# A change to a kernel

A Trainium2 kernel in Tile for eight cores. Each change is traced through the code before it is run; then its result is given, and at the end why.

## The inputs

From the reference program:

~~~python
kernel_name = 'mk_conv_attn_hybrid_d2_conv_nhwc256_r4_6891e7'
~~~

The reference program's inputs, by name, type and shape, before any split over the cores:

~~~text
x: bfloat16 [32, 16, 16, 64]
L0_conv_w_q: bfloat16 [1, 1, 64, 256]
L0_conv_w_k: bfloat16 [1, 1, 64, 256]
L0_conv_w_v: bfloat16 [1, 1, 64, 256]
L0_conv_w_local: bfloat16 [3, 3, 256, 256]
L0_conv_b_local: bfloat16 [256]
L0_conv_w_out: bfloat16 [1, 1, 256, 64]
L0_conv_b_out: bfloat16 [64]
L1_attn_gamma: bfloat16 [64]
L1_attn_beta: bfloat16 [64]
L1_attn_Wq: bfloat16 [64, 256]
L1_attn_Wk: bfloat16 [64, 256]
L1_attn_Wv: bfloat16 [64, 256]
L1_attn_Wg: bfloat16 [64, 256]
L1_attn_bg: bfloat16 [256]
L1_attn_Wo: bfloat16 [256, 64]
L1_attn_bo: bfloat16 [64]
L1_ffn_router_w: bfloat16 [8, 64]
L1_ffn_w1: bfloat16 [8, 682, 64]
L1_ffn_w2: bfloat16 [8, 64, 682]
L1_ffn_w3: bfloat16 [8, 682, 64]
~~~

## The kernel

This version passes the check below. Parts that the changes do not touch are left out, as marked.

~~~python
import concourse.bass as bass
import concourse.tile as tile
from concourse import mybir
from concourse.masks import make_identity
ALL8 = ("core_a", "core_b", "hbm")
GROUPS = [list(range(8))]
F32 = mybir.dt.float32
BF = mybir.dt.bfloat16
U32 = mybir.dt.uint32
I32 = mybir.dt.int32
U16 = mybir.dt.uint16
ACT = mybir.ActivationFunctionType
OP = mybir.AluOpType
AX = mybir.AxisListType
NE, H = 8, 682
NT = 23
NSL = 24 * 128
RND = 12582912.0
# ... lines 19 to 24 stand in the diff
    shape[axis] = n
    return a.to_broadcast(shape)
def kernel(tc, ins, outs):
    nc = tc.nc
    ins = {k: v[tuple(slice(None) for _ in v.shape)] for k, v in ins.items()}
    with tc.sbuf_pool(name="const", bufs=1) as cp, tc.sbuf_pool(name="work", bufs=1) as wp:
        _body(tc, nc, ins, outs, cp, wp)
def _body(tc, nc, ins, outs, cp, wp):
    V, S, G, T = nc.vector, nc.scalar, nc.gpsimd, nc.tensor
    ident = cp.tile([128, 128], BF, name="ident")
    G.memset(ident[:], 0.0)
    idi = G.affine_select(out=ident[:], in_=ident[:], pattern=[[-1, 128]], compare_op=OP.not_equal, fill=1.0, base=0, channel_multiplier=1)
    X = wp.tile([128, 8, 64], BF, name="X")
    nc.sync.dma_start(out=X[:].rearrange("p i c -> p (i c)"),
                      in_=ins["x"].rearrange("b h w c -> (b h w c)").rearrange("(p f) -> p f", p=128))
    wqk = cp.tile([64, 2, 256], BF, name="wqk")
    nc.sync.dma_start(out=wqk[:, 0, :], in_=ins["L0_conv_w_q"].rearrange("a b c d -> (a b c) d"))
    nc.sync.dma_start(out=wqk[:, 1, :], in_=ins["L0_conv_w_k"].rearrange("a b c d -> (a b c) d"))
    wv = cp.tile([128, 256], BF, name="wv")
    for hh in range(2):
        nc.sync.dma_start(out=wv[hh * 64:hh * 64 + 64, :], in_=ins["L0_conv_w_v"].rearrange("a b c d -> (a b c) d"))
    S.preload_act_table_set("natural_log_exp_and_others")
    wout = cp.tile([128, 2, 64], BF, name="wout")
    nc.sync.dma_start(out=wout[:], in_=ins["L0_conv_w_out"].rearrange("a b (k p) d -> p (a b k) d", p=128))
    wloc = cp.tile([128, 9, 2, 256], BF, name="wloc")
    nc.sync.dma_start(out=wloc[:], in_=ins["L0_conv_w_local"].rearrange("a b (k p) d -> p (a b) k d", p=128))
    bloc = cp.tile([128, 2], BF, name="bloc")
    vecs = cp.tile([128, 8], BF, name="vecs")
    rows = cp.tile([1, 2, 64], BF, name="rows")
    with nc.allow_non_contiguous_dma(reason="small vectors"):
        nc.sync.dma_start(out=bloc[:], in_=ins["L0_conv_b_local"].rearrange("(k p) -> p k", p=128))
    nc.sync.dma_start(out=rows[:, 0, :], in_=ins["L0_conv_b_out"].rearrange("(o p) -> o p", o=1))
    nc.sync.dma_start(out=rows[:, 1, :], in_=ins["L1_attn_bo"].rearrange("(o p) -> o p", o=1))
    with nc.allow_non_contiguous_dma(reason="small vectors"):
        for hh in range(2):
            sl = slice(hh * 64, hh * 64 + 64)
            nc.sync.dma_start(out=vecs[sl, 0:1], in_=ins["L1_attn_gamma"].rearrange("(p o) -> p o", o=1))
            nc.sync.dma_start(out=vecs[sl, 1:2], in_=ins["L1_attn_beta"].rearrange("(p o) -> p o", o=1))
        nc.sync.dma_start(out=vecs[:, 2:4], in_=ins["L1_attn_bg"].rearrange("(k p) -> p k", p=128))
    w1s = cp.tile([128, 4, 256], BF, name="w1s")
    for hh in range(2):
        for j, nm in enumerate(("Wq", "Wk", "Wv", "Wg")):
            if (nm == "Wk" and hh == 0) or (nm == "Wq" and hh == 1) or (nm == "Wv" and hh == 1) or (nm == "Wg" and hh == 0):
                continue
            nc.sync.dma_start(out=w1s[hh * 64:hh * 64 + 64, j, :], in_=ins["L1_attn_" + nm])
    wo = cp.tile([128, 2, 64], BF, name="wo")
    nc.sync.dma_start(out=wo[:], in_=ins["L1_attn_Wo"].rearrange("(k p) d -> p k d", p=128))
    rw = cp.tile([8, 64], BF, name="rw")
    nc.sync.dma_start(out=rw[:], in_=ins["L1_ffn_router_w"])
    w13 = cp.tile([128, 8, 6, 2, 64], BF, name="w13")
    for e in range(NE):
        for j, nm in enumerate(("w1", "w3")):
            src = ins["L1_ffn_" + nm]
            nc.sync.dma_start(out=w13[:, e, 0:5, j, :], in_=src[e, 0:640, :].rearrange("(k p) c -> p k c", p=128))
    for j, nm in enumerate(("w1", "w3")):
        nc.sync.dma_start(out=w13[0:42, :, 5, j, :], in_=ins["L1_ffn_" + nm][:, 640:682, :].rearrange("e p c -> p e c"))
    w2n = cp.tile([128, 4, H], BF, name="w2n")
    nc.sync.dma_start(out=w2n[:], in_=ins["L1_ffn_w2"].rearrange("(q t) c h -> (t c) q h", t=2))
    pair = cp.tile([128, 64, 2], F32, name="pair")
    V.tensor_copy(out=pair[:], in_=bcast(ident[:].rearrange("p (a t) -> p a t", t=2)[:, :, 0], 2, 2))
    pair2 = cp.tile([128, 64, 2], F32, name="pair2")
    V.tensor_copy(out=pair2[:], in_=bcast(ident[:].rearrange("p (a t) -> p a t", t=2)[:, :, 1], 2, 2))
    V.tensor_tensor(out=pair[:], in0=pair[:], in1=pair2[:], op=OP.add)
    V.tensor_scalar(out=pair[:], in0=pair[:], scalar1=0.5, scalar2=None, op0=OP.mult)
    pairm = pair[:].rearrange("p a t -> p (a t)")
    sel = cp.tile([128, 8, 64], BF, name="sel")
    seli = V.tensor_tensor(out=sel[:], in0=bcast(ident[:, 0:8], 2, 64), in1=bcast(ident[:, 64:72], 2, 64), op=OP.add)
    eps_gn = cp.tile([128, 4], F32, name="eps_gn")
# ... lines 93 to 95 left out
    with tc.issue_after(seli.ins):
        for j in range(2):
            nm = wp.tile([128, 128], BF, name=f"nm{j}")
            V.memset(nm[:], 0.0)
            nms.append(nm)
    VB = wp.tile([128, 16, 4, 2, 33], BF, name="VB")
    pads = wp.tile([128, 4, 18, 18], BF, name="pads")
    cT = wp.tile([128, 8, 4, 16, 2], BF, name="cT")
    WE = cp.tile([128, 2, 3, 64], BF, name="WE")
    with tc.issue_after(idi.ins):
        G.memset(pads[:], 0.0)
        G.memset(VB[0:64, :, :, 1, :], 0.0)
        G.memset(VB[64:128, :, :, 0, :], 0.0)
        G.memset(VB[0:64, :, :, 0, 32:33], 1.0)
        G.memset(VB[64:128, :, :, 1, 32:33], 1.0)
        G.memset(cT[64:128], 0.0)
        padi = G.memset(WE[64:128, 1], 0.0)
    def rsqrt(out, in_, bias, scale, tmp):
        S.activation(out=tmp, in_=in_, func=ACT.Ln, bias=bias, scale=scale)
        S.activation(out=out, in_=tmp, func=ACT.Exp, scale=-0.5)
# ... lines 116 to 121 stand in the diff
                T.transpose(out=xT[u:u + 64, i * 128:(i + 1) * 128], in_=X[:, i, :], identity=ident[:])
        xTv = xT[:].rearrange("p (i b s) -> p i b s", i=8, b=4)
        st = wp.tile([128, 4, 6], F32, name="st")
        mv = wp.tile([128, 4, 2], F32, name="mv")
        for b in range(4):
            V.bn_stats(out=st[:, b, :], in_=xTv[:, :, b, :])
        for b in range(4):
            V.bn_aggr(out=mv[:, b, :], in_=st[:, b, :])
        me = wp.tile([128, 2, 4], F32, name="me")
        V.tensor_copy(out=me[:, 0, :], in_=mv[:, :, 0])
        V.tensor_tensor(out=me[:, 1, :], in0=mv[:, :, 0], in1=mv[:, :, 0], op=OP.mult)
        V.tensor_tensor(out=me[:, 1, :], in0=me[:, 1, :], in1=mv[:, :, 1], op=OP.add)
        gps = bank()
        T.matmul(out=gps[:, 0:8], lhsT=pairm, rhs=me[:].rearrange("p a b -> p (a b)"), start=True, stop=True)
        gm = wp.tile([128, 8], F32, name="gm")
        V.tensor_copy(out=gm[:], in_=gps[:, 0:8])
        gv = wp.tile([128, 4], F32, name="gv")
        V.tensor_tensor(out=gv[:], in0=gm[:, 0:4], in1=gm[:, 0:4], op=OP.mult)
        V.tensor_tensor(out=gv[:], in0=gm[:, 4:8], in1=gv[:], op=OP.subtract)
        V.tensor_scalar(out=gv[:], in0=gv[:], scalar1=0.0, scalar2=None, op0=OP.max)
# ... lines 142 to 144 left out
        nb = wp.tile([128, 4], F32, name="nb")
        V.scalar_tensor_tensor(out=nb[:], in0=gm[:, 0:4], scalar=-1.0, in1=rs[:], op0=OP.mult, op1=OP.mult)
        xin = xT[:].rearrange("p (i b y x) -> p b x y i", i=8, b=4, x=2)
        xw = wp.tile([128, 4, 2, 16, 8], BF, name="xw")
        for b in range(4):
            if b % 2 == 0:
                V.tensor_scalar(out=xw[:, b], in0=xin[:, b], scalar1=rs[:, b:b + 1], scalar2=nb[:, b:b + 1], op0=OP.mult, op1=OP.add)
            else:
                S.activation(out=xw[:, b], in_=xin[:, b], func=ACT.Identity, scale=rs[:, b:b + 1], bias=nb[:, b:b + 1])
        for b in range(4):
            for (r, y0) in ((slice(0, 64), 1), (slice(64, 128), 0)):
                G.tensor_copy(out=pads[r, b, y0:y0 + 16, 1:17].rearrange("p y (w x) -> p w y x", w=2), in_=xw[r, b])
        wT = cp.tile([32, 2, 8, 64], BF, name="wT")
        wTp = bank(BF)
        for j in range(2):
            for h in range(8):
                T.transpose(out=wTp[0:32, (j * 8 + h) * 64:(j * 8 + h) * 64 + 64], in_=wqk[:, j, h * 32:h * 32 + 32],
                            identity=ident[0:64, 0:64])
        S.copy(out=wT[:].rearrange("p a b c -> p (a b c)"), in_=wTp[0:32, :])
        Ap = bank()
        for h in range(8):
            r = slice((h // 4) * 64, (h // 4) * 64 + 64)
            T.matmul(out=Ap[r, (h % 4) * 64:(h % 4) * 64 + 64], lhsT=wT[:, 1, h, :], rhs=wT[:, 0, h, :], start=True, stop=True)
        A = cp.tile([128, 256], BF, name="A")
        S.copy(out=A[:], in_=Ap[:, 0:256])
        wvT = cp.tile([128, 2, 64], BF, name="wvT")
        wvp = bank(BF)
        for kh in range(2):
            T.transpose(out=wvp[:, kh * 64:kh * 64 + 64], in_=wv[0:64, kh * 128:kh * 128 + 128], identity=ident[0:64, 0:64])
        S.copy(out=wvT[:].rearrange("p a b -> p (a b)"), in_=wvp[:, 0:128])
        GT = cp.tile([128, 9, 2, 64], BF, name="GT")
        for t0 in (0, 4, 8):
            n = min(4, 9 - t0)
            gp = bank()
# ... lines 179 to 184 left out
            S.copy(out=GT[:, t0:t0 + n].rearrange("p a b c -> p (a b c)"), in_=gp[:, 0:n * 128])
        wep = bank()
# ... lines 187 to 193 left out
        S.copy(out=WE[0:64].rearrange("p a b c -> p (a b c)"), in_=wep[0:64, 0:384])
        S.copy(out=WE[64:128, 0].rearrange("p b c -> p (b c)"), in_=wep[64:128, 0:192])
# ... lines 196 to 198 left out
        for kh in range(2):
            T.matmul(out=bp[:, 0:64], lhsT=bloc[:, kh:kh + 1].to_broadcast([128, 128]), rhs=wout[:, kh, :], start=(kh == 0), stop=False)
        T.matmul(out=bp[:, 0:64], lhsT=ones[:], rhs=rows[:, 0, :], start=False, stop=True)
        T.matmul(out=bp[:, 64:128], lhsT=ones[:], rhs=rows[:, 1, :], start=True, stop=True)
        bias = cp.tile([128, 2, 64], F32, name="bias")
        S.copy(out=bias[:].rearrange("p a b -> p (a b)"), in_=bp[:, 0:128])
# ... lines 205 to 221 left out
        def keys(b):
# ... lines 223 to 229 left out
            for hp in range(2):
                dst = kp[:, hp * 2:hp * 2 + 2].rearrange("p a w y -> p (a w y)")
# ... lines 232 to 248 left out
        def scores(b):
            kp = st8[b]["kp"]
            D = [pp.tile([128, 512], F32, name="D", tag="D", bufs=4) for _ in range(2)]
# ... lines 252 to 263 left out
        def exps(b):
            D, nm = st8[b]["D"], st8[b]["nm"]
# ... lines 266 to 268 left out
            S.copy(out=nmT[:], in_=nmp[:, 0:128])
            P = ap.tile([128, 8, 2, 64], BF, name="P")
            for h2 in range(2):
                r = slice(h2 * 64, h2 * 64 + 64)
                T.matmul(out=D[h2][:], lhsT=nmT[r], rhs=sel[r].rearrange("p a b -> p (a b)"), start=False, stop=True, skip_group_check=True)
            for h2 in range(2):
                S.activation(out=P[:, :, h2, :], in_=D[h2][:].rearrange("p (q j) -> p q j", j=64), func=ACT.Exp, scale=SC)
            st8[b]["P"] = P
        def flip(b):
            P = st8[b]["P"]
            PTp = bank(BF)
            for q in range(8):
                T.transpose(out=PTp[:, q * 128:q * 128 + 128], in_=P[:, q].rearrange("p a b -> p (a b)"), identity=ident[:])
# ... lines 282 to 284 left out
        def values(b):
            PT = st8[b]["PT"]
            st8[b]["on"] = []
            for wx in range(2):
                O = bank()
# ... lines 290 to 294 left out
                R = ap.tile([128, 8], F32, name="R", bufs=4)
                V.reciprocal(out=R[:], in_=Ov[:, :, 32])
                on = ap.tile([128, 8, 32], BF, name="on", bufs=4)
                V.tensor_tensor(out=on[:], in0=Ov[:, :, 0:32], in1=bcast(R[:], 2, 32), op=OP.mult)
                st8[b]["on"].append(on)
        def merge(b):
            otp = bank(BF)
            for wx in range(2):
                for kh in range(2):
                    T.transpose(out=otp[:, kh * 256 + wx * 128:kh * 256 + wx * 128 + 128],
                                in_=st8[b]["on"][wx][:, kh * 4:kh * 4 + 4].rearrange("p a b -> p (a b)"), identity=ident[:])
            for kh in range(2):
                S.copy(out=OT[:, kh, :, b].rearrange("p x y w -> p w y x"),
                       in_=otp[:, kh * 256:kh * 256 + 256].rearrange("p (w y x) -> p w y x", w=2, y=16))
        with tc.sbuf_pool(name="att", bufs=2) as ap:
# ... lines 310 to 326 left out
                    conv(tau - 2)
        x1p = bank()
        for i in range(8):
            T.matmul(out=x1p[:, i * 64:i * 64 + 64], lhsT=cT[:, i].rearrange("p b y w -> p (b y w)"), rhs=ident[:, 0:64], start=True, stop=False)
            for kh in range(2):
                T.matmul(out=x1p[:, i * 64:i * 64 + 64], lhsT=OT[:, kh, i].rearrange("p b y w -> p (b y w)"), rhs=wout[:, kh, :],
                         start=False, stop=(kh == 1))
        x1 = wp.tile([128, 512], BF, name="x1")
        V.tensor_tensor(out=x1[:], in0=x1p[:], in1=xb[:].rearrange("p a b -> p (a b)"), op=OP.add)
        with tc.issue_after(xbi.ins):
            F16 = mybir.dt.float16
            onesq = cp.tile([128, 128], BF, name="onesq")
            G.memset(onesq[:], 1.0)
            tri = cp.tile([128, 128], BF, name="tri")
# ... lines 341 to 359 stand in the diff
                V.tensor_copy(out=rep[:, g, :].rearrange("p (l t) -> p l t", t=32),
                              in_=bcast(ident[:, g * 32:g * 32 + 32], 1, 4))
            bd = wp.tile([128, 8, 4, 32], BF, name="bd")
            G.memset(bd[:], 0.0)
            fX = wp.tile([128, 3, 1024], BF, name="fX")
            G.memset(fX[:, 0, :], 0.0)
            G.memset(fX[:, 2, :], 0.0)
            WA = cp.tile([128, 8, 384 + H], BF, name="WA")
            G.memset(WA[:, :, 320:384], 0.0)
            vecf = cp.tile([128, 8], F32, name="vecf")
            V.tensor_copy(out=vecf[:, 0:4], in_=vecs[:, 0:4])
            V.tensor_scalar(out=vecf[:, 2:4], in0=vecf[:, 2:4], scalar1=0.5, scalar2=None, op0=OP.mult)
            V.tensor_scalar(out=wo[:], in0=wo[:], scalar1=0.5, scalar2=None, op0=OP.mult)
        def up_weights(es):
            for e in es:
                ps = pp.tile([128, 1024], BF, name="wps", tag="wps", bufs=1)
                for k, (o, n) in enumerate(CH):
                    T.transpose(out=ps[:, o:o + n], in_=w13[0:n, e, k].rearrange("p a b -> p (a b)"), identity=ident[0:n, 0:n])
                S.copy(out=WA[:, e, 384:384 + H], in_=ps[:, 0:H])
        def down_weights(ks):
            for k in ks:
                o, n = CH[k]
                ps = pp.tile([128, 1024], BF, name="wps", tag="wps", bufs=1)
                for q in range(4):
                    T.transpose(out=ps[0:n, q * 128:q * 128 + 128], in_=w2n[:, q, o:o + n], identity=ident[:])
                S.copy(out=WA[0:n, :, k * 64:k * 64 + 64], in_=ps[0:n, 0:512].rearrange("p (e c) -> p e c", c=64))
        t = wp.tile([128, 8, 64], BF, name="t")
        tf = t[:].rearrange("p a b -> p (a b)")
        with tc.collective(replica_groups=GROUPS, shared_outs=[tf], sems=1) as cc:
            (recv,) = cc.sems
            inc = cc.remote_dma_broadcast_einops(tf, x1[:], remote_sem=recv, rearrange="R (b S l) f -> S (l R b) f",
                                                 sizes={"b": 4, "l": 4})
            cc.wait_inc(recv, inc, acquire=[tf])
        def layernorm(src, out, scale, bias, tag):
            st = wp.tile([128, 8, 6], F32, name="lst" + tag)
            for i in range(8):
                V.bn_stats(out=st[:, i, :], in_=src[:, i, :])
# ... lines 397 to 414 stand in the diff
        G.tensor_tensor(out=tb[:], in0=t[:], in1=bcast(bias[:, 1, :], 1, 8), op=OP.add)
        mT = wp.tile([128, 8, 4, 32], BF, name="mT")
        mTf = mT[:].rearrange("p a b c -> p (a b c)")
        mp = bank(BF)
# ... lines 419 to 431 stand in the diff
                        T.matmul(out=ps[g * 32:g * 32 + 32, hh * 256:hh * 256 + 256], lhsT=w1s[r, j, h * 32:h * 32 + 32],
                                 rhs=mT[r, :, g, :], start=True, stop=True, tile_position=(j * 64, g * 32))
                dst = qk[j][:, hp * 2:hp * 2 + 2].rearrange("p a b -> p (a b)")
                if j == 0:
                    V.tensor_copy(out=dst, in_=ps[:])
                else:
                    S.copy(out=dst, in_=ps[:])
        lg = bank()
        for kh in range(2):
            for i in range(8):
                for h4 in range(4):
                    h = kh * 4 + h4
# ... lines 444 to 458 stand in the diff
        gt = wp.tile([128, 2, 1024], BF, name="gt")
        for kh in range(2):
            for n in range(2):
# ... lines 462 to 500 stand in the diff
                        h = kh * 4 + h4
                        T.matmul(out=ps[h4 * 32:h4 * 32 + 32, ii * 128:ii * 128 + 128], lhsT=vt[:, i, h * 32:h * 32 + 32],
# ... lines 503 to 532 stand in the diff
        idx = wp.tile([128, 8, 8], U32, name="idx")
        for i in range(8):
            V.max(out=srt[:, i, :], in_=rl[:, i, :])
# ... lines 536 to 541 stand in the diff
        with tc.issue_after(zei.ins):
            S.preload_act_table_set("silu_and_others")
        zs = wp.tile([128, 8], F32, name="zs")
        V.tensor_reduce(out=zs[:], in_=ze[:], axis=AX.X, op=OP.add)
        z2 = wp.tile([128, 8], F32, name="z2")
        V.tensor_tensor(out=z2[:], in0=ze[:, :, 0], in1=ze[:, :, 1], op=OP.add)
        V.scalar_tensor_tensor(out=z2[:], in0=zs[:], scalar=1e-9, in1=z2[:], op0=OP.mult, op1=OP.add)
# ... lines 549 to 614 stand in the diff
    GCH = [(0, 3), (3, 6), (9, 6), (15, 6), (21, 2)]
    LAG = 3
    wbs = []
    for j in range(NB):
        wb = wp.tile([128, 1152], BF, name=f"wb{j}")
        G.memset(wb[:, 384 + H:], 0.0)
# ... lines 621 to 627 stand in the diff
        def load(t):
            wb = wbs[t % NB]
            r = nc.sync.value_load(eti[0:1, t:t + 1], min_val=0, max_val=7)
            nc.sync.dma_start(out=wb[:, 0:384 + H], in_=WA[:, bass.ds(r, 1), :].rearrange("p o f -> p (o f)"))
        for t in range(NB):
            load(t)
        def prep(t):
            for c, (t0, n) in enumerate(GCH):
                if t == t0:
                    m = n * 128 + (2 if n == 2 else 0)
                    G.indirect_copy(xs[c][:, 0:m], fT, idxd[:, t0 * 8:t0 * 8 + (m + 15) // 16], i_know_this_is_slow=True)
                if t0 <= t < t0 + n:
                    xsl[t] = xs[c][:, (t - t0) * 128:(t - t0) * 128 + 128]
        chunks = [(t, k) for t in range(NT) for k in range(6)]
        units = [chunks[j:j + 4] for j in range(0, len(chunks), 4)]
        ys = {q: pp.tile([128, 512], F32, name="y" + q, tag="y" + q, bufs=1) for q in "ab"}
        hhs = {}
        def up(u):
            h1 = pp.tile([128, 512], F32, name="h1", tag="h1", bufs=2)
            h3 = pp.tile([128, 512], F32, name="h3", tag="h3", bufs=4)
            for j, (t, k) in enumerate(units[u]):
# ... lines 649 to 657 left out
            S.activation(out=sg[:, 0:n], in_=h1[:, 0:n], func=ACT.Silu)
            hh = fpool.tile([128, 512], BF, name="hh", bufs=6)
            V.tensor_tensor(out=hh[:, 0:n], in0=sg[:, 0:n], in1=h3[:, 0:n], op=OP.mult)
            hhs[u] = hh
        def down(u):
            for j, (t, k) in enumerate(units[u]):
                cs = slice((t % 8) * 64, (t % 8) * 64 + 64)
# ... lines 665 to 671 left out
                if k == 5 and (t % 2 == 1 or t == NT - 1):
                    t0 = t - t % 2
                    n = (t - t0 + 1) * 64
                    yc = fpool.tile([128, 128], F32, name="yc")
                    cs = slice((t0 % 8) * 64, (t0 % 8) * 64 + n)
                    S.copy(out=yc[:, 0:n], in_=ys["a"][:, cs])
                    yo = fpool.tile([128, 128], BF, name="yo", bufs=6)
                    V.tensor_tensor(out=yo[:, 0:n], in0=yc[:, 0:n], in1=ys["b"][:, cs], op=OP.add)
                    for q in range(t0, t + 1):
                        sc = G.indirect_dma_start(out=Y2[:, :], out_offset=bass.IndirectOffsetOnAxis(ap=dst[:, q:q + 1], axis=0),
                                                  in_=yo[:, (q - t0) * 64:(q - t0) * 64 + 64], in_offset=None,
                                                  bounds_check=2047, oob_is_err=False)
                        for o in scs:
                            tc.declare_no_dep(sc.ins, o, reason="slots write rows of their own")
                        scs.append(sc.ins)
        for u in range(len(units) + LAG):
            if u < len(units):
# ... lines 689 to 709 stand in the diff
~~~

## The check

Each version is built for the chip and then run in the instruction-level simulator with its race detector on. The run must end, and the outputs must be finite and agree with the reference within bounds. A version can fail by a data race, a semaphore race, a deadlock, NaN or inf, wrong values, a read of memory that it has not written, or a refusal by the build. The simulator fills memory that was never written with NaN and refuses most reads of bytes that still belong to an earlier tile. Tile gives a tile its slot at its first write; tiles of one tag take their slots in the order in which the code first writes them, while other ready work may be reordered; a deadlock over slots is found when the kernel is built.

## Change 1, to the kernel above

~~~diff
--- before.py
+++ after.py
@@ -19,6 +19,7 @@
 CH = [(0, 128), (128, 128), (256, 128), (384, 128), (512, 128), (640, 42)]
 def input_shard_spec():
     return {"x": (ALL8, None, None, None)}
+NOSYNC = mybir.DependencyInfo(mybir.DependencyClass.NoSync, mybir.DependencyReason.DATA)
 def bcast(ap, axis, n):
     a = ap.unsqueeze(axis)
     shape = list(a.shape)
@@ -116,6 +117,8 @@
     with tc.psum_pool(name="psA", bufs=4) as pp:
         def bank(dt=F32):
             return pp.tile([128, 512 if dt == F32 else 1024], dt, name="ps", tag="ps", bufs=3)
+        def bankD():
+            return pp.tile([128, 512], F32, name="D", tag="D", bufs=4)
         xT = bank(BF)
         for i in range(8):
             for u in (0, 64):
@@ -341,19 +344,17 @@
             G.affine_select(out=tri[:], in_=onesq[:], pattern=[[1, 128]], compare_op=OP.is_gt, fill=0.0, base=0, channel_multiplier=-1)
             mask8 = cp.tile([128, 8], F32, name="mask8")
             V.tensor_reduce(out=mask8[:], in_=ident[:].rearrange("p (b a) -> p b a", a=16), axis=AX.X, op=OP.add)
-            rep16 = cp.tile([16, 8, 16], F16, name="rep16")
-            V.tensor_copy(out=rep16[:], in_=bcast(ident[0:16, 0:16], 1, 8))
+            rep16 = cp.tile([128, 8, 16], F16, name="rep16")
+            V.tensor_reduce(out=rep16[:, 0, :], in_=ident[:].rearrange("p (g a) -> p a g", a=32)[:, 0:16], axis=AX.X, op=OP.max)
+            V.tensor_copy(out=rep16[:, 1:8, :], in_=bcast(rep16[:, 0, :], 1, 7))
+            ntok = cp.tile([128, 2, 8], F32, name="ntok")
             iot = cp.tile([128, NSL // 16], F32, name="iot")
             G.iota(iot[:], pattern=[[1, NSL // 16]], base=0, channel_multiplier=0, allow_small_or_imprecise_dtypes=True)
             ioth = cp.tile([128, NSL // 16], F16, name="ioth")
             V.tensor_copy(out=ioth[:], in_=iot[:])
             tokid = cp.tile([128, 2, 8], F32, name="tokid")
             G.iota(tokid[:], pattern=[[1024, 2], [1, 8]], base=1, channel_multiplier=8, allow_small_or_imprecise_dtypes=True)
-            iota128 = cp.tile([128, 8], F32, name="iota128")
-            V.tensor_scalar(out=iota128[:], in0=iot[:, 0:8], scalar1=128.0, scalar2=None, op0=OP.mult)
-            cexc = cp.tile([128, 8, 8], F32, name="cexc")
-            V.tensor_tensor(out=cexc[:], in0=bcast(iota128[:], 2, 8), in1=bcast(iota128[:], 1, 8), op=OP.is_gt)
-            V.tensor_scalar(out=cexc[:], in0=cexc[:], scalar1=128.0, scalar2=None, op0=OP.mult)
+            V.tensor_scalar(out=ntok[:], in0=tokid[:], scalar1=-1.0, scalar2=None, op0=OP.mult)
             iota = iot[:, 0:8]
             rep = cp.tile([128, 4, 128], BF, name="rep")
             for g in range(4):
@@ -397,18 +398,22 @@
             mean = wp.tile([128, 8], F32, name="lmean" + tag)
             var = wp.tile([128, 8], F32, name="lvar" + tag)
             d = wp.tile([128, 8], F32, name="ld" + tag)
-            V.tensor_tensor(out=mean[:], in0=st[:, :, 1], in1=st[:, :, 4], op=OP.add)
             V.tensor_tensor(out=d[:], in0=st[:, :, 1], in1=st[:, :, 4], op=OP.subtract)
             V.tensor_tensor(out=var[:], in0=st[:, :, 2], in1=st[:, :, 5], op=OP.add)
             V.tensor_tensor(out=d[:], in0=d[:], in1=d[:], op=OP.mult)
             V.scalar_tensor_tensor(out=var[:], in0=d[:], scalar=16.0, in1=var[:], op0=OP.mult, op1=OP.add)
-            V.tensor_scalar(out=mean[:], in0=mean[:], scalar1=0.5, scalar2=None, op0=OP.mult)
             r = wp.tile([128, 8], F32, name="lr" + tag)
             tmp = wp.tile([128, 8], F32, name="lt" + tag)
             rsqrt(r[:], var[:], bias, scale / 64.0, tmp[:])
+            V.tensor_tensor(out=mean[:], in0=st[:, :, 1], in1=st[:, :, 4], op=OP.add)
+            nb = wp.tile([128, 8], F32, name="lnb" + tag)
+            V.scalar_tensor_tensor(out=nb[:], in0=mean[:], scalar=-0.5, in1=r[:], op0=OP.mult, op1=OP.mult)
             for i in range(8):
-                V.tensor_scalar(out=out[:, i, :], in0=src[:, i, :], scalar1=mean[:, i:i + 1], scalar2=r[:, i:i + 1],
-                                op0=OP.subtract, op1=OP.mult)
+                if i % 2 == 0:
+                    V.tensor_scalar(out=out[:, i, :], in0=src[:, i, :], scalar1=r[:, i:i + 1], scalar2=nb[:, i:i + 1],
+                                    op0=OP.mult, op1=OP.add)
+                else:
+                    S.activation(out=out[:, i, :], in_=src[:, i, :], func=ACT.Identity, scale=r[:, i:i + 1], bias=nb[:, i:i + 1])
         mh = wp.tile([128, 8, 64], BF, name="mh")
         layernorm(t, mh, 1.0 + 1e-5, eps_gn[:, 1:2], "1")
         tb = wp.tile([128, 8, 64], F32, name="tb")
@@ -419,13 +424,13 @@
         for i in range(8):
             for u in (0, 64):
                 T.transpose(out=mp[u:u + 64, i * 128:i * 128 + 128], in_=mh[:, i, :], identity=ident[:])
-        for hh in range(2):
-            V.tensor_scalar(out=mTf[:, hh * 512:hh * 512 + 512], in0=mp[:, hh * 512:hh * 512 + 512], scalar1=vecf[:, 0:1], scalar2=vecf[:, 1:2], op0=OP.mult, op1=OP.add)
+        V.tensor_scalar(out=mTf[:, 0:512], in0=mp[:, 0:512], scalar1=vecf[:, 0:1], scalar2=vecf[:, 1:2], op0=OP.mult, op1=OP.add)
+        S.activation(out=mTf[:, 512:1024], in_=mp[:, 512:1024], func=ACT.Identity, scale=vecf[:, 0:1], bias=vecf[:, 1:2])
         qk = [wp.tile([128, 8, 256], BF, name="q1"), wp.tile([128, 8, 256], BF, name="k1")]
         for hp in range(4):
             for j in range(2):
                 r = slice(j * 64, j * 64 + 64)
-                ps = bank()
+                ps = bank() if j == 0 else bankD()
                 for hh in range(2):
                     h = hp * 2 + hh
                     for g in range(4):
@@ -444,15 +449,44 @@
                     T.matmul(out=lg[h4 * 32:h4 * 32 + 32, kh * 32:kh * 32 + 32], lhsT=qk[0][:, h, i * 32:i * 32 + 32],
                              rhs=qk[1][:, h, i * 32:i * 32 + 32], start=(i == 0), stop=(i == 7))
         lgs = wp.tile([128, 64], F32, name="lgs")
-        V.tensor_copy(out=lgs[:], in_=lg[:, 0:64])
+        V.tensor_scalar(out=lgs[:], in0=lg[:, 0:64], scalar1=(32 * 256) ** -0.5, scalar2=None, op0=OP.mult)
         lga = wp.tile([128, 8, 64], F32, name="lga")
         with tc.collective(replica_groups=GROUPS, shared_outs=[lga[:]], sems=1) as cc:
             (recv,) = cc.sems
             inc = cc.remote_dma_broadcast_einops(lga[:], lgs[:], remote_sem=recv, repeat="R p f -> S p R f")
             cc.wait_inc(recv, inc, acquire=[lga[:]])
+        ls = wp.tile([128, 64], F32, name="ls")
+        V.tensor_reduce(out=ls[:], in_=lga[:].rearrange("p r f -> p f r"), axis=AX.X, op=OP.add)
+        lsv = ls[:].rearrange("p (a t) -> p a t", t=32)
+        lm = wp.tile([128, 2], F32, name="lm")
+        V.tensor_reduce(out=lm[:], in_=lsv, axis=AX.X, op=OP.max, negate=True)
+        lz = wp.tile([128, 2], F32, name="lz")
+        le = wp.tile([128, 2, 32], F32, name="le")
+        for a in range(2):
+            expi = S.activation(out=le[:, a, :], in_=lsv[:, a, :], func=ACT.Exp, bias=lm[:, a:a + 1], accum_out=lz[:, a:a + 1])
+        V.reciprocal(out=lz[:], in_=lz[:])
+        at = wp.tile([128, 64], BF, name="at")
+        V.tensor_tensor(out=at[:].rearrange("p (a t) -> p a t", t=32), in0=le[:], in1=bcast(lz[:], 2, 32), op=OP.mult)
+        atT = wp.tile([128, 64], BF, name="atT")
+        V.transpose(out=atT[:], in_=at[:])
+        rp = bank()
+        for g in range(4):
+            T.matmul(out=rp[:, g * 64:g * 64 + 64], lhsT=rep[:, g, :], rhs=atT[:], start=True, stop=True)
+        rpv = rp[:, 0:256].rearrange("p (g k s) -> p k g s", g=4, k=2)
+        bdv = bd[:].rearrange("p (k g) l s -> p k g l s", k=2)
+        bdc = []
+        for g in range(4):
+            r = slice(g * 32, g * 32 + 32)
+            if g % 2 == 0:
+                c = V.tensor_copy(out=bdv[r, :, :, g, :], in_=rpv[r])
+            else:
+                c = S.copy(out=bdv[r, :, :, g, :], in_=rpv[r])
+            for o in bdc:
+                tc.declare_no_dep(c.ins, o, reason="each copy has partitions of its own")
+            bdc.append(c.ins)
         vt = wp.tile([128, 8, 256], BF, name="vt")
         for ip in range(4):
-            ps = bank()
+            ps = bankD()
             for j in range(2):
                 T.matmul(out=ps[:, j * 256:j * 256 + 256], lhsT=mTf[0:64, (2 * ip + j) * 128:(2 * ip + j) * 128 + 128], rhs=w1s[0:64, 2, :], start=True, stop=True)
             V.tensor_copy(out=vt[:, 2 * ip:2 * ip + 2].rearrange("p a b -> p (a b)"), in_=ps[:])
@@ -462,39 +496,13 @@
                 ps = bank()
                 T.matmul(out=ps[:], lhsT=w1s[64:128, 3, kh * 128:kh * 128 + 128], rhs=mTf[64:128, n * 512:n * 512 + 512], start=True, stop=True)
                 tanhi = S.activation(out=gt[:, kh, n * 512:n * 512 + 512], in_=ps[:], func=ACT.Tanh, scale=0.5, bias=vecf[:, 2 + kh:3 + kh])
-        SC1 = (32 * 256) ** -0.5
-        ls = wp.tile([128, 64], F32, name="ls")
-        V.tensor_reduce(out=ls[:], in_=lga[:].rearrange("p r f -> p f r"), axis=AX.X, op=OP.add)
-        lsv = ls[:].rearrange("p (a t) -> p a t", t=32)
-        lm = wp.tile([128, 2], F32, name="lm")
-        V.tensor_reduce(out=lm[:], in_=lsv, axis=AX.X, op=OP.max)
-        V.tensor_tensor(out=lsv, in0=lsv, in1=bcast(lm[:], 2, 32), op=OP.subtract)
-        with tc.issue_after(tanhi.ins):
-            expi = S.activation(out=ls[:], in_=ls[:], func=ACT.Exp, scale=SC1)
-        with tc.issue_after(expi.ins):
-            S.preload_act_table_set("natural_log_exp_and_others")
-        lz = wp.tile([128, 2], F32, name="lz")
-        V.tensor_reduce(out=lz[:], in_=lsv, axis=AX.X, op=OP.add)
-        V.reciprocal(out=lz[:], in_=lz[:])
-        at = wp.tile([128, 64], BF, name="at")
-        V.tensor_tensor(out=at[:].rearrange("p (a t) -> p a t", t=32), in0=lsv, in1=bcast(lz[:], 2, 32), op=OP.mult)
-        atT = wp.tile([128, 64], BF, name="atT")
-        V.transpose(out=atT[:], in_=at[:])
-        rp = bank()
-        for g in range(4):
-            T.matmul(out=rp[:, g * 64:g * 64 + 64], lhsT=rep[:, g, :], rhs=atT[:], start=True, stop=True)
-        rpv = rp[:, 0:256].rearrange("p (g k s) -> p k g s", g=4, k=2)
-        bdv = bd[:].rearrange("p (k g) l s -> p k g l s", k=2)
-        for g in range(4):
-            r = slice(g * 32, g * 32 + 32)
-            if g % 2 == 0:
-                V.tensor_copy(out=bdv[r, :, :, g, :], in_=rpv[r])
-            else:
-                S.copy(out=bdv[r, :, :, g, :], in_=rpv[r])
+        pre = S.preload_act_table_set("natural_log_exp_and_others")
+        for o in (tanhi, expi):
+            tc.add_manual_dep(pre.ins, o.ins.name, NOSYNC, reason="the table serves what follows")
         og = wp.tile([128, 2, 1024], BF, name="og")
         for n in range(2):
             for kh in range(2):
-                ps = bank()
+                ps = bankD()
                 for ii in range(4):
                     i = n * 4 + ii
                     for h4 in range(4):
@@ -503,30 +511,35 @@
                                  rhs=bd[:, h].rearrange("p a b -> p (a b)"), start=True, stop=True)
                 V.scalar_tensor_tensor(out=og[:, kh, n * 512:n * 512 + 512], in0=gt[:, kh, n * 512:n * 512 + 512], scalar=1.0,
                                        in1=ps[:], op0=OP.add, op1=OP.mult)
-        x2p = bank()
-        for i in range(8):
-            for kh in range(2):
-                T.matmul(out=x2p[:, i * 64:i * 64 + 64], lhsT=og[:, kh, i * 128:i * 128 + 128], rhs=wo[:, kh, :], start=(kh == 0), stop=(kh == 1))
         x2 = wp.tile([128, 8, 64], F32, name="x2")
-        V.tensor_tensor(out=x2[:].rearrange("p a b -> p (a b)"), in0=x2p[:], in1=tb[:].rearrange("p a b -> p (a b)"), op=OP.add)
+        for n in range(2):
+            x2p = bank()
+            for i in range(n * 4, n * 4 + 4):
+                for kh in range(2):
+                    T.matmul(out=x2p[:, (i % 4) * 64:(i % 4) * 64 + 64], lhsT=og[:, kh, i * 128:i * 128 + 128], rhs=wo[:, kh, :], start=(kh == 0), stop=(kh == 1))
+            V.tensor_tensor(out=x2[:, n * 4:n * 4 + 4].rearrange("p a b -> p (a b)"), in0=x2p[:, 0:256],
+                            in1=tb[:, n * 4:n * 4 + 4].rearrange("p a b -> p (a b)"), op=OP.add)
         fh = wp.tile([128, 8, 64], BF, name="fh")
         layernorm(x2, fh, 1.0, eps_gn[:, 0:1], "2")
-        fT = fX[:, 1, :]
+        fXf = fX[:].rearrange("p a b -> p (a b)")
+        fT = fXf[:, 1024:2048]
         fp = bank(BF)
         for i in range(8):
             for u in (0, 64):
                 T.transpose(out=fp[u:u + 64, i * 128:i * 128 + 128], in_=fh[:, i, :], identity=ident[:])
         fpv = fp[:].rearrange("c (i p) -> c p i", i=8)
-        fTv = fT.rearrange("c (p i) -> c p i", i=8)
-        V.tensor_copy(out=fTv[:, 0:64], in_=fpv[:, 0:64])
-        S.copy(out=fTv[:, 64:128], in_=fpv[:, 64:128])
+        fTv = fXf[:, 1025:2049].rearrange("c (p i) -> c p i", i=8)
+        c0 = V.tensor_copy(out=fTv[:, 0:64], in_=fpv[:, 0:64])
+        c1 = S.copy(out=fTv[:, 64:128], in_=fpv[:, 64:128])
+        tc.declare_no_dep(c1.ins, c0.ins, reason="columns of their own")
+        S.copy(out=fT[:, 0:1], in_=fp[:, 1023:1024])
         rwp = bank(BF)
         T.transpose(out=rwp[0:64, 0:8], in_=rw[:], identity=ident[0:8, 0:8])
         rwT = cp.tile([64, 8], BF, name="rwT")
         S.copy(out=rwT[:], in_=rwp[0:64, 0:8])
         lp = bank()
         for i in range(8):
-            T.matmul(out=lp[:, i * 8:i * 8 + 8], lhsT=fX[0:64, 1, bass.ds(i, 128, step=8)], rhs=rwT[:], start=True, stop=True)
+            T.matmul(out=lp[:, i * 8:i * 8 + 8], lhsT=fXf[0:64, bass.ds(1025 + i, 128, step=8)], rhs=rwT[:], start=True, stop=True)
         rl = wp.tile([128, 8, 8], F32, name="rl")
         V.tensor_copy(out=rl[:].rearrange("p a b -> p (a b)"), in_=lp[:, 0:64])
         srt = wp.tile([128, 8, 8], F32, name="srt")
@@ -536,6 +549,70 @@
             V.max_index(out=idx[:, i, :], in_max=srt[:, i, :], in_values=rl[:, i, :])
         idf = wp.tile([128, 8, 2], F32, name="idf")
         V.tensor_copy(out=idf[:], in_=idx[:, :, 0:2])
+        oh = wp.tile([128, 2, 8, 8], F32, name="oh")
+        V.tensor_tensor(out=oh[:], in0=bcast(bcast(iota, 1, 8), 1, 2), in1=bcast(idf[:].rearrange("p i k -> p k i"), 3, 8), op=OP.is_equal)
+        M = wp.tile([128, 72], BF, name="M")
+        V.memset(M[:, 64:72], 0.0)
+        V.tensor_tensor(out=M[:, 0:64].rearrange("p (i e) -> p i e", e=8), in0=oh[:, 0], in1=oh[:, 1], op=OP.add)
+        pfx = bank()
+        T.matmul(out=pfx[:, 0:72], lhsT=tri[:], rhs=M[:], start=True, stop=False)
+        for d in range(1, 9):
+            T.matmul(out=pfx[:, 8 * d:72], lhsT=onesq[:], rhs=M[:, 0:72 - 8 * d], start=False, stop=(d == 8))
+        tl = wp.tile([128, 9], F32, name="tl")
+        V.memset(tl[:, 0:1], 0.0)
+        V.tensor_scalar(out=tl[:, 1:9], in0=pfx[:, 64:72], scalar1=1.0 / 128.0, scalar2=127.0 / 256.0, op0=OP.mult, op1=OP.add)
+        V.tensor_scalar(out=tl[:, 1:9], in0=tl[:, 1:9], scalar1=RND, scalar2=RND, op0=OP.add, op1=OP.subtract)
+        base = wp.tile([128, 8], F32, name="base")
+        V.tensor_tensor_scan(out=base[:], data0=tl[:, 0:8], data1=tl[:, 0:8], initial=0.0, op0=OP.add, op1=OP.bypass)
+        sl = wp.tile([128, 8, 8], F32, name="sl")
+        V.scalar_tensor_tensor(out=sl[:], in0=bcast(base[:], 1, 8), scalar=128.0, in1=pfx[:, 0:64].rearrange("p (i e) -> p i e", e=8), op0=OP.mult, op1=OP.add)
+        ete = wp.tile([1, 24, 8], F32, name="ete")
+        V.tensor_tensor(out=ete[:], in0=bcast(iot[0:1, 0:24], 2, 8), in1=bcast(base[0:1, :], 1, 24), op=OP.is_ge)
+        etf = wp.tile([1, 24], F32, name="etf")
+        V.tensor_reduce(out=etf[:], in_=ete[:], axis=AX.X, op=OP.add)
+        eti = wp.tile([1, 24], I32, name="eti")
+        V.tensor_scalar(out=eti[:], in0=etf[:], scalar1=1.0, scalar2=None, op0=OP.subtract)
+        ohs = wp.tile([128, 2, 8, 8], F32, name="ohs")
+        V.tensor_tensor(out=ohs[:], in0=oh[:], in1=bcast(sl[:], 1, 2), op=OP.mult)
+        slk = wp.tile([128, 2, 8], F32, name="slk")
+        V.tensor_reduce(out=slk[:], in_=ohs[:], axis=AX.X, op=OP.add)
+        sa = wp.tile([128, 2, 8], F32, name="sa")
+        sb = wp.tile([128, 2, 8], F32, name="sb")
+        V.tensor_scalar(out=sb[:], in0=slk[:], scalar1=1.0 / 16.0, scalar2=-15.0 / 32.0, op0=OP.mult, op1=OP.add)
+        V.tensor_scalar(out=sb[:], in0=sb[:], scalar1=RND, scalar2=RND, op0=OP.add, op1=OP.subtract)
+        V.scalar_tensor_tensor(out=sa[:], in0=sb[:], scalar=-16.0, in1=slk[:], op0=OP.mult, op1=OP.add)
+        nsb = wp.tile([128, 2, 8], F32, name="nsb")
+        V.tensor_scalar(out=nsb[:], in0=sb[:], scalar1=-1.0, scalar2=None, op0=OP.mult)
+        Ah = wp.tile([128, 16, 32], F16, name="Ah")
+        V.tensor_tensor(out=Ah[:], in0=bcast(iot[:, 0:32], 1, 16), in1=bcast(sa[:].rearrange("p k i -> p (k i)"), 2, 32), op=OP.is_equal)
+        W16 = NSL // 16
+        invp = bank()
+        for j in range(16):
+            k, i = j // 8, j % 8
+            Bh = wp.tile([128, W16], F16, name=f"Bh{j}")
+            if j % 8 in (2, 4, 6):
+                ab = wp.tile([128, W16], F32, name=f"ab{j}")
+                S.activation(out=ab[:], in_=iot[:], func=ACT.Abs, bias=nsb[:, k, i:i + 1])
+                S.activation(out=Bh[:], in_=ab[:], func=ACT.Relu, scale=ntok[:, k, i:i + 1], bias=tokid[:, k, i:i + 1])
+            else:
+                V.tensor_scalar(out=Bh[:], in0=ioth[:], scalar1=sb[:, k, i:i + 1], scalar2=tokid[:, k, i:i + 1], op0=OP.is_equal, op1=OP.mult)
+            g = j % 4
+            T.matmul(out=invp[g * 32:g * 32 + 32, 0:W16], lhsT=Ah[:, j, :], rhs=Bh[:], start=(j < 4), stop=(j >= 12), skip_group_check=True)
+        invs = wp.tile([128, W16], F16, name="invs")
+        V.tensor_copy(out=invs[:], in_=invp[:, 0:W16])
+        invr = bank()
+        T.matmul(out=invr[:, 0:W16], lhsT=rep16[:].rearrange("p g a -> p (g a)"), rhs=invs[:], start=True, stop=True)
+        idxd = wp.tile([128, W16], U16, name="idxd")
+        V.tensor_copy(out=idxd[:], in_=invr[:, 0:W16])
+        V.tensor_scalar(out=idxd[:], in0=idxd[:], scalar1=1023, scalar2=None, op0=OP.bitwise_and)
+        dsm = wp.tile([128, 24, 8], F32, name="dsm")
+        V.tensor_tensor(out=dsm[:], in0=invr[:, 0:NSL // 16].rearrange("p (t g) -> p t g", g=8), in1=bcast(mask8[:], 1, 24), op=OP.mult)
+        dsf = wp.tile([128, 24], F32, name="dsf")
+        V.tensor_reduce(out=dsf[:], in_=dsm[:], axis=AX.X, op=OP.add)
+        dsz = wp.tile([128, 24], F32, name="dsz")
+        V.tensor_scalar(out=dsz[:], in0=dsf[:], scalar1=0.0, scalar2=5000.0, op0=OP.is_equal, op1=OP.mult)
+        dst = wp.tile([128, 24], I32, name="dst")
+        V.scalar_tensor_tensor(out=dst[:], in0=dsf[:], scalar=-1.0, in1=dsz[:], op0=OP.add, op1=OP.add)
         ze = wp.tile([128, 8, 8], F32, name="ze")
         V.tensor_tensor(out=ze[:], in0=srt[:], in1=bcast(srt[:, :, 0], 2, 8), op=OP.subtract)
         zei = S.activation(out=ze[:], in_=ze[:], func=ACT.Exp)
@@ -549,66 +626,6 @@
         V.reciprocal(out=z2[:], in_=z2[:])
         gk = wp.tile([128, 8, 2], F32, name="gk")
         V.tensor_tensor(out=gk[:], in0=ze[:, :, 0:2], in1=bcast(z2[:], 2, 2), op=OP.mult)
-        oh = wp.tile([128, 2, 8, 8], F32, name="oh")
-        V.tensor_tensor(out=oh[:], in0=bcast(bcast(iota, 1, 8), 1, 2), in1=bcast(idf[:].rearrange("p i k -> p k i"), 3, 8), op=OP.is_equal)
-        M = wp.tile([128, 72], BF, name="M")
-        V.memset(M[:, 64:72], 0.0)
-        V.tensor_tensor(out=M[:, 0:64].rearrange("p (i e) -> p i e", e=8), in0=oh[:, 0], in1=oh[:, 1], op=OP.add)
-        pfx = bank()
-        T.matmul(out=pfx[:, 0:72], lhsT=tri[:], rhs=M[:], start=True, stop=False)
-        for d in range(1, 9):
-            T.matmul(out=pfx[:, 8 * d:72], lhsT=onesq[:], rhs=M[:, 0:72 - 8 * d], start=False, stop=(d == 8))
-        gtc = wp.tile([128, 8, 8], F32, name="gtc")
-        V.tensor_tensor(out=gtc[:], in0=bcast(pfx[:, 64:72], 2, 8), in1=bcast(iota128[:], 1, 8), op=OP.is_gt)
-        tl = wp.tile([128, 8], F32, name="tl")
-        V.tensor_reduce(out=tl[:], in_=gtc[:], axis=AX.X, op=OP.add)
-        cum = wp.tile([128, 8, 8], F32, name="cum")
-        V.tensor_tensor(out=cum[:], in0=cexc[:], in1=bcast(tl[:], 1, 8), op=OP.mult)
-        base = wp.tile([128, 8], F32, name="base")
-        V.tensor_reduce(out=base[:], in_=cum[:], axis=AX.X, op=OP.add)
-        sl = wp.tile([128, 8, 8], F32, name="sl")
-        V.tensor_tensor(out=sl[:], in0=pfx[:, 0:64].rearrange("p (i e) -> p i e", e=8), in1=bcast(base[:], 1, 8), op=OP.add)
-        ete = wp.tile([1, 24, 8], F32, name="ete")
-        bse = wp.tile([1, 8], F32, name="bse")
-        V.tensor_scalar(out=bse[:], in0=base[0:1, :], scalar1=1.0 / 128.0, scalar2=None, op0=OP.mult)
-        V.tensor_tensor(out=ete[:], in0=bcast(iot[0:1, 0:24], 2, 8), in1=bcast(bse[:], 1, 24), op=OP.is_ge)
-        etf = wp.tile([1, 24], F32, name="etf")
-        V.tensor_reduce(out=etf[:], in_=ete[:], axis=AX.X, op=OP.add)
-        eti = wp.tile([1, 24], I32, name="eti")
-        V.tensor_scalar(out=eti[:], in0=etf[:], scalar1=1.0, scalar2=None, op0=OP.subtract)
-        ohs = wp.tile([128, 2, 8, 8], F32, name="ohs")
-        V.tensor_tensor(out=ohs[:], in0=oh[:], in1=bcast(sl[:], 1, 2), op=OP.mult)
-        slk = wp.tile([128, 2, 8], F32, name="slk")
-        V.tensor_reduce(out=slk[:], in_=ohs[:], axis=AX.X, op=OP.add)
-        sa = wp.tile([128, 2, 8], F32, name="sa")
-        sb = wp.tile([128, 2, 8], F32, name="sb")
-        V.tensor_scalar(out=sb[:], in0=slk[:], scalar1=1.0 / 16.0, scalar2=-15.0 / 32.0, op0=OP.mult, op1=OP.add)
-        V.tensor_scalar(out=sb[:], in0=sb[:], scalar1=RND, scalar2=RND, op0=OP.add, op1=OP.subtract)
-        V.scalar_tensor_tensor(out=sa[:], in0=sb[:], scalar=-16.0, in1=slk[:], op0=OP.mult, op1=OP.add)
-        Ah = wp.tile([128, 16, 16], F16, name="Ah")
-        V.tensor_tensor(out=Ah[:], in0=bcast(iot[:, 0:16], 1, 16), in1=bcast(sa[:].rearrange("p k i -> p (k i)"), 2, 16), op=OP.is_equal)
-        Bh = wp.tile([128, 16, NSL // 16], F16, name="Bh")
-        invp = bank()
-        for j in range(16):
-            k, i = j // 8, j % 8
-            V.tensor_scalar(out=Bh[:, j, :], in0=ioth[:], scalar1=sb[:, k, i:i + 1], scalar2=tokid[:, k, i:i + 1], op0=OP.is_equal, op1=OP.mult)
-            T.matmul(out=invp[0:16, 0:NSL // 16], lhsT=Ah[:, j, :], rhs=Bh[:, j, :], start=(j == 0), stop=(j == 15))
-        invs = wp.tile([16, NSL // 16], F16, name="invs")
-        V.tensor_copy(out=invs[:], in_=invp[0:16, 0:NSL // 16])
-        invr = bank()
-        T.matmul(out=invr[:, 0:NSL // 16], lhsT=rep16[:].rearrange("p g a -> p (g a)"), rhs=invs[:], start=True, stop=True)
-        idxd = wp.tile([128, NSL // 16], U16, name="idxd")
-        invi = wp.tile([128, NSL // 16], U16, name="invi")
-        V.tensor_scalar(out=invi[:], in0=invr[:, 0:NSL // 16], scalar1=1.0, scalar2=None, op0=OP.subtract)
-        V.tensor_scalar(out=idxd[:], in0=invi[:], scalar1=1023, scalar2=None, op0=OP.bitwise_and)
-        dsm = wp.tile([128, 24, 8], F32, name="dsm")
-        V.tensor_tensor(out=dsm[:], in0=invr[:, 0:NSL // 16].rearrange("p (t g) -> p t g", g=8), in1=bcast(mask8[:], 1, 24), op=OP.mult)
-        dsf = wp.tile([128, 24], F32, name="dsf")
-        V.tensor_reduce(out=dsf[:], in_=dsm[:], axis=AX.X, op=OP.add)
-        dsz = wp.tile([128, 24], F32, name="dsz")
-        V.tensor_scalar(out=dsz[:], in0=dsf[:], scalar1=0.0, scalar2=5000.0, op0=OP.is_equal, op1=OP.mult)
-        dst = wp.tile([128, 24], I32, name="dst")
-        V.scalar_tensor_tensor(out=dst[:], in0=dsf[:], scalar=-1.0, in1=dsz[:], op0=OP.add, op1=OP.add)
         up_weights(range(8))
         down_weights(range(6))
     NB = 6
@@ -621,7 +638,6 @@
         wbs.append(wb)
     Y2 = tc.dram_tile([2048, 64], BF, name="Y2")
     xs = [wp.tile([128, n * 128 + 2], BF, name=f"xs{c}") for c, (_, n) in enumerate(GCH)]
-    res = wp.tile([128, 8, 64], BF, name="res")
     with tc.psum_pool(name="psB", bufs=3) as pp, tc.sbuf_pool(name="ffn", bufs=3) as fpool:
         scs = []
         xsl = {}
@@ -689,21 +705,25 @@
                 up(u)
             if u >= LAG:
                 down(u - LAG)
-    yr = wp.tile([128, 2, 8, 64], BF, name="yr")
-    y2v = Y2[:, :].rearrange("(k p i) c -> k p (i c)", k=2, p=128)
-    for k, eng in enumerate((nc.sync, nc.scalar)):
-        eng.dma_start(out=yr[:, k].rearrange("p i c -> p (i c)"), in_=y2v[k])
-    yt = wp.tile([128, 2, 8, 64], F32, name="yt")
-    G.tensor_tensor(out=yt[:, 0], in0=yr[:, 0], in1=bcast(gk[:, :, 0], 2, 64), op=OP.mult)
-    V.tensor_tensor(out=yt[:, 1], in0=yr[:, 1], in1=bcast(gk[:, :, 1], 2, 64), op=OP.mult)
-    V.tensor_tensor(out=yt[:, 1], in0=yt[:, 1], in1=x2[:], op=OP.add)
-    V.tensor_tensor(out=res[:], in0=yt[:, 0], in1=yt[:, 1], op=OP.add)
-    full = wp.tile([128, 8, 512], BF, name="full")
-    with tc.collective(replica_groups=GROUPS, shared_outs=[full[:]], sems=1) as cc:
-        (recv,) = cc.sems
-        inc = cc.remote_dma_broadcast_einops(full[:], res[:].rearrange("p a b -> p (a b)"), remote_sem=recv, repeat="R p f -> S p R f")
-        cc.wait_inc(recv, inc, acquire=[full[:]])
-    ovl = outs[0].rearrange("s h w c -> s (h w c)").rearrange("s (R l f) -> l s R f", R=8, l=4)
-    for l in range(4):
-        eng = (nc.sync, nc.scalar)[l % 2]
-        eng.dma_start(out=ovl[l], in_=full[l * 32:l * 32 + 32])
+    yr = wp.tile([128, 2, 2, 256], BF, name="yr")
+    y2v = Y2[:, :].rearrange("(k p h i) c -> h k p (i c)", k=2, p=128, h=2)
+    yt = wp.tile([128, 2, 2, 4, 64], F32, name="yt")
+    ovl = outs[0].rearrange("s h w c -> s (h w c)").rearrange("s (R l h f) -> h l s R f", R=8, l=4, h=2)
+    for h in range(2):
+        for k, eng in enumerate((nc.sync, nc.scalar)):
+            eng.dma_start(out=yr[:, h, k], in_=y2v[h, k])
+    for h in range(2):
+        i4 = slice(h * 4, h * 4 + 4)
+        G.tensor_tensor(out=yt[:, h, 0], in0=yr[:, h, 0].rearrange("p (i c) -> p i c", c=64), in1=bcast(gk[:, i4, 0], 2, 64), op=OP.mult)
+        V.tensor_tensor(out=yt[:, h, 1], in0=yr[:, h, 1].rearrange("p (i c) -> p i c", c=64), in1=bcast(gk[:, i4, 1], 2, 64), op=OP.mult)
+        V.tensor_tensor(out=yt[:, h, 1], in0=yt[:, h, 1], in1=x2[:, i4], op=OP.add)
+        res = wp.tile([128, 256], BF, name=f"res{h}")
+        V.tensor_tensor(out=res[:].rearrange("p (i c) -> p i c", c=64), in0=yt[:, h, 0], in1=yt[:, h, 1], op=OP.add)
+        full = wp.tile([128, 8, 256], BF, name=f"full{h}")
+        with tc.collective(replica_groups=GROUPS, shared_outs=[full[:]], sems=1) as cc:
+            (recv,) = cc.sems
+            inc = cc.remote_dma_broadcast_einops(full[:], res[:], remote_sem=recv, repeat="R p f -> S p R f")
+            cc.wait_inc(recv, inc, acquire=[full[:]])
+        for l in range(4):
+            eng = (nc.sync, nc.scalar)[l % 2]
+            eng.dma_start(out=ovl[h, l], in_=full[l * 32:l * 32 + 32])
~~~

### Trace

1. Hunks in order.
 - `NOSYNC` is a new module constant.
 - `bankD()` makes tiles of tag "D", bufs 4.
 - `rep16` grows to [128, 8, 16]; `ntok` is new; `iota128` and `cexc` go.
 - `layernorm` uses `nb` and splits its rows between V and S.
 - `mTf` is split between V and S; the j = 1 projections use `bankD`.
 - `lgs` is scaled, and the softmax block moves ahead of `vt`, with `negate`, `accum_out` and `declare_no_dep` on the `bd` copies.
 - The table preload gets manual edges.
 - `og` uses `bankD`, and `x2p` becomes two halves.
 - `fTv` shifts by one column, with `declare_no_dep(c1, c0)`.
 - Routing is rewritten (`tl`, scan, `Ah` 32 wide, four row groups, Abs/Relu rows) and moves ahead of `ze`.
 - The tail runs in two halves h.

2. PSUM slots in psA: "ps" has 3, "D" has 4 and "wps" has 1, so 8 banks in all. `bankD` names the same shape and bufs as the existing `D` tiles and adds no bank. In the qk loop, `ps` on "ps" (j = 0) is freed by V and on "D" (j = 1) by S. The tag order is lg, rp, then the gt tiles. rp waits for the collective, whose inputs come from lg. Nothing before rp needs a later slot, so no cycle forms.

3. Names: do `iota128`, `cexc`, `bse` or `invi` still have readers? Their uses (`gtc`, `cum`, `ete`, `idxd`) are replaced. `iota = iot[:, 0:8]` stays for `oh`. `res` is now created in the tail loop before its use.

4. Layernorm: the old form is (x - mean)·r with mean = (m1+m4)/2. The new one has nb = (m1+m4)·(-0.5)·r, giving x·r + nb, which is equal. `mean` is written before `nb` reads it. `vecf` and `nb` are fp32 [P, 1] operands, legal on ScalarE. The two readers of `mp` have no exemption, so Tile orders them.

5. Softmax: `lgs` carries 8192^-0.5, so the sum over ranks is scaled. `negate=True` gives minus the maximum, taken as the bias, and exp(l - max) follows. `accum_out` writes `lz[:, 0:1]` and then `lz[:, 1:2]`, so both columns exist before the reciprocal. `at` = le/lz agrees with the old result.

6. `bd` copies: g = 0 on V has partitions 0–31, g = 1 on S has 32–63, then 64–95 and 96–127. The exemption lets V and S read the one bank `rp` together. The Trainium skill's PSUM page says that different quadrants of a bank may be accessed at once, and every pair here differs in quadrant. The writes are disjoint too. The slices by `r` close this one.

7. Preload: `add_manual_dep(pre.ins, o.ins.name, NOSYNC, ...)` ties it to `tanhi` and `expi`, both traced earlier and on the same engine. No cycle is visible if the call means that `pre` follows them.

8. x2: n = 0 writes columns 0–255 for i = 0..3, and n = 1 does the same for i = 4..7 in another bank. Each pair starts with kh = 0. The sums land in `x2[:, 0:4]` and `x2[:, 4:8]`, a full cover.

9. `fXf[:, 1025:2049]` seen as (p i): is it in bounds? fX holds 3072 columns. Token 0 goes to 1025 and token 1023 to 2048. The lp slice for i = 7 ends at 1032 + 127·8 = 2048. `fT[:, 0:1]` takes fp column 1023, which is i = 7, p = 127, token 1023. The index (t+1) & 1023 gives t+1 for t < 1023 and 0 for t = 1023, so the gather matches. An empty slot gives 0, a written column, and its `dst` of 4999 lies above the bound 2047.

10. Now the exemption on that pair:
 `c0 = V.tensor_copy(out=fTv[:, 0:64], in_=fpv[:, 0:64])`
 `c1 = S.copy(out=fTv[:, 64:128], in_=fpv[:, 64:128])`
 `tc.declare_no_dep(c1.ins, c0.ins, reason="columns of their own")`.
 The outputs are columns 1025–1536 and 1537–2048, disjoint. The inputs both lie in `fp = bank(BF)`: 1024 × 2 = 2048 bytes, exactly one bank. For i = 0, V reads fp columns 0–63 and S reads 64–127; for i = 7 they read 896–959 and 960–1023. Both cover partitions 0–127, so all four quadrants are shared.

11. Does anything else order c0 and c1? Both wait for the last transpose into `fp`. c1 reads nothing that c0 wrote. The third copy, `S.copy(out=fT[:, 0:1], ...)`, has no exemption against c0, but it stands after c1 on S and so does not hold c1. The PSUM page counts two reads by ScalarE and VectorE on one bank and quadrant as a collision, at disjoint columns too. The only edge Tile had to make here was the bank edge, and the declaration removes it. Unlike step 6, the access splits by column and not by quadrant. The two streams are ready on the same event and overlap.

12. Prefix: tl = round(count/128 + 127/256). Count 0 gives 0.496 → 0; 1 gives 0.504 → 1; 128 gives 1.496 → 1; 129 gives 1.504 → 2. The scan over tl[0:8], with tl[0] = 0 and `bypass` passing the sum, gives the tiles before each expert. `sl` multiplies by 128, and `ete` compares in tile units. Only one operand of `sl` lies in PSUM.

13. Inversion: Ah's columns 16–31 are zero because sa stays in 0..15. j = 0..3 start quadrants 0..3, and j = 12..15 stop them. `first_mm` clears only the quadrants written, so the groups do not disturb each other, and all 128 rows of `invp` get data. `rep16[p, g, a]` is 1 where p % 32 = a, so the four rows are summed. For the Abs/Relu rows, a distance of 0 gives tokid and a distance of at least 1 gives at most 0, hence 0. Token ids up to 2048 are exact in fp16. The `max` reduce into F16 accumulates no sum.

14. Tail: `(k p h i) c` with i = 4 gives row k·1024 + 8p + 4h + i, as the i4 slices expect. In `ovl`, 8·4·2·256 = 16384 per sample, and `full[l*32:...]` is [32, 8, 256]. Each half has its own `full` tile and receive semaphore. The shapes agree.

15. Weighing: the arithmetic of the rewrite holds. The one open fault is step 10, an overlap of V and S reads in one bank across every quadrant with its edge removed. It should be reported as a PSUM bank conflict. Doubt remains on whether two reads are counted by the check and on how far the declaration reaches. The forecast is a data race at `fp`.

Verdict before the run: it fails with a data race (chance of passing: 42 in 100).

### Result

The version failed with a data race.

~~~text
concourse.bass_interp.WorkerRaceCondition: Worker process crashed during simulation: 1 (exit code 1), 2 (exit code 1), 3 (exit code 1), 4 (exit code 1), 5 (exit code 1), 6 (exit code 1), 7 (exit code 1), 8 (exit code 1)
Worker 1 raised bass_rust.PsumBankConflict: PSUM bank conflict (core 0): DVE READ(ps_1184) and the earlier Activation READ(ps_1184) both use PSUM bank 1, partitions 0-31, and nothing orders them: the earlier instruction is Activation instruction #90 and engine DVE is only synchronized with Activation instructions through #88. Two engines may not access one 2048-byte PSUM bank within the same 32-partition quadrant at the same time, reads included and whether or not their bytes overlap (here partitions 0-127 on Activation and 0-127 on DVE): the bank is one single-ported RAM per partition and the [cut]
Prior Instruction I-1202 : ACT TensorCopy wait:S[PE_88]>=670 out=[dt.bfloat16@fX_782_set+1537:[[3072, 128], [1, 512]]] in=[dt.bfloat16@ps_1184_set+64:[[1024, 128], [1, 64], [128, 8]]]  update:S[Activation_88]++1 layer=timed_kernel
Current Instruction I-1201 : DVE TensorCopy wait:S[PE_88]>=670 out=[dt.bfloat16@fX_782_set+1025:[[3072, 128], [1, 512]]] in=[dt.bfloat16@ps_1184_set:[[1024, 128], [1, 64], [128, 8]]]  update:S[DVE_88]++1 layer=timed_kernel
Prior Instruction Traceback:
File "kernel.py", line 32, in kernel
_body(tc, nc, ins, outs, cp, wp)
File "kernel.py", line 533, in _body
c1 = S.copy(out=fTv[:, 64:128], in_=fpv[:, 64:128])
~~~

## Trying a fix

Step 10 found this fault. The message's I-1201 is `c0` on DVE, I-1202 is `c1` on Activation; both read `ps_1184`, the `fp` bank, over partitions 0-127 after PE count 670. A repair must restore their order; dropping `tc.declare_no_dep(c1.ins, c0.ins, ...)` does that and keeps both copies.

~~~diff
--- before.py
+++ after.py
@@ -530,7 +530,6 @@
         fpv = fp[:].rearrange("c (i p) -> c p i", i=8)
         fTv = fXf[:, 1025:2049].rearrange("c (p i) -> c p i", i=8)
-        c0 = V.tensor_copy(out=fTv[:, 0:64], in_=fpv[:, 0:64])
-        c1 = S.copy(out=fTv[:, 64:128], in_=fpv[:, 64:128])
-        tc.declare_no_dep(c1.ins, c0.ins, reason="columns of their own")
+        V.tensor_copy(out=fTv[:, 0:64], in_=fpv[:, 0:64])
+        S.copy(out=fTv[:, 64:128], in_=fpv[:, 64:128])
         S.copy(out=fT[:, 0:1], in_=fp[:, 1023:1024])
         rwp = bank(BF)
~~~

Without the declaration Tile again orders the two reads of the `fp` bank, as it did before the change, so this conflict goes. The `bd` copies keep their exemption: those pairs lie in different quadrants, and they ran before `fp` without a report. The rest of the run is untested: the inversion in row groups, the one-column shift, and the two collectives of the tail may still hide a fault. The arithmetic holds in the trace, so passing is more likely than not. Chance of passing: 72 in 100.

The patched version passed the check.

The pass confirms the bank conflict as the fault and the forecast that Tile would order the copies. "A repair must restore their order" is too strong: a bank for each reader would also remove the conflict. The patch cures the fault and gives up only the overlap of `c0` and `c1`. No run tested the row groups, the shifted columns or the tail alone, and the patched version was not run on a chip.

## Why change 1 failed

The deciding rule is in the message and in the Trainium skill's PSUM page: two engines may not use one bank and quadrant at once, reads included. Before the change the same two copies stood without the declaration, and Tile serialised them.

A chip could be harmed as well, where the two reads overlap in time: that page measured ScalarE-read with VectorE-read raising `PSUM_COLLISION`, mostly with wrong data. This kernel was not run there.

The trace in hindsight. Step 10 decided it, with step 11, and both hold.

The result settles the doubts of step 15: the check counts two reads as a conflict, and the declaration does reach the bank edge. The patched version keeps the `bd` copies of step 6 under the same kind of declaration, split by quadrant, and it passes. Step 7 rested on an assumed direction for `add_manual_dep`.

To carry over. Where a change declares two instructions on different engines independent, check their PSUM inputs as well as their outputs: disjoint columns of one bank still conflict, while disjoint 32-partition quadrants do not.
